# A change to a kernel

A Trainium2 kernel in Tile. Each change is traced through the code before it is run; then its result is given, and at the end why.

## The inputs

From the reference program:

~~~python
kernel_name = 'mk_adaln_d1_jaxref_r4_bb4f68'
~~~

The reference program's inputs, by name, type and shape:

~~~text
L0_attn_x: float32 [8, 2048, 256]
L0_attn_Wq: float32 [256, 1024]
L0_attn_Wk: float32 [256, 1024]
L0_attn_Wv: float32 [256, 1024]
L0_attn_Wo: float32 [1024, 256]
L0_attn_Wa: float32 [256, 16]
L0_attn_ba: float32 [16]
L0_ffn_gate_W: float32 [256, 8]
L0_ffn_gate_b: float32 [8]
L0_ffn_expert_W: float32 [8, 256, 256]
L0_ffn_expert_b: float32 [8, 256]
L0_c: float32 [8, 256]
L0_wmod: float32 [256, 1536]
~~~

## The kernel

This version passes the check below.

~~~python
from contextlib import ExitStack
import concourse.bass as bass
import concourse.tile as tile
from concourse import mybir
from concourse.masks import make_identity
from concourse._compat import with_exitstack
F32 = mybir.dt.float32
AF = mybir.ActivationFunctionType
ALU = mybir.AluOpType
AX = mybir.AxisListType
P = 128
C = 128
G = 2
GT = G * C
DH = 64
LN_EPS = 1e-5
ATTN_EPS = 1e-6
DECAY_SHIFT = 2.0
W_MIN = 0.1
SCORE_MIN = 1e-4
TOP_K = 2
@with_exitstack
def adaln_block_kernel(
    ctx: ExitStack,
    tc: tile.TileContext,
    x: bass.AP,
    wq: bass.AP,
    wk: bass.AP,
    wv: bass.AP,
    wo: bass.AP,
    wa: bass.AP,
    ba: bass.AP,
    gate_w: bass.AP,
    gate_b: bass.AP,
    expert_w: bass.AP,
    expert_b: bass.AP,
    c: bass.AP,
    wmod: bass.AP,
    out: bass.AP,
):
    nc = tc.nc
    B, N, D = x.shape
    F = wq.shape[1]
    H = F // DH
    NP = H // 2
    KD = D // P
    E = gate_w.shape[1]
    NG = N // GT
    cpool = ctx.enter_context(tc.tile_pool(name="cpool", bufs=1))
    psum = ctx.enter_context(tc.tile_pool(name="psum", bufs=2, space=bass.MemoryType.PSUM))
    dram = ctx.enter_context(tc.tile_pool(name="dram", bufs=3, space=bass.MemoryType.DRAM))
    def mm_tile(name):
        return psum.tile([P, 512], F32, tag="mm", name=name, bufs=3)
    def sm_tile(name):
        return psum.tile([P, 4, C], F32, tag="sm", name=name, bufs=2)
    def sc_tile(name):
        return psum.tile([P, 4, C], F32, tag="sc", name=name, bufs=3)
    nc.scalar.preload_act_table_set("natural_log_exp_and_others")
    ident = cpool.tile([P, P], F32, tag="ident", name="ident")
    make_identity(nc, ident)
    ones = cpool.tile([P, P], F32, tag="ones", name="ones")
    nc.gpsimd.memset(ones, 1.0)
    sel = cpool.tile([P, 2, 32], F32, tag="sel", name="sel")
    nc.gpsimd.memset(sel, 0.0)
    for u in range(2):
        for q in range(2):
            nc.gpsimd.memset(sel[q * DH : (q + 1) * DH, u, 2 * q + u : 2 * q + u + 1], 1.0)
    firsts = cpool.tile([P, G, E], F32, tag="firsts", name="firsts")
    for e in range(E):
        nc.vector.memset(firsts[:, :, e : e + 1], float(E - e))
    c_sb = cpool.tile([B, D], F32, tag="c_sb", name="c_sb")
    nc.sync.dma_start(out=c_sb, in_=c)
    wgate_sb = cpool.tile([P, KD, 2, D], F32, tag="wgate_sb", name="wgate_sb")
    wmod_v = wmod.rearrange("(k p) (n s d) -> p k n s d", p=P, n=2, d=D)
    for k in range(KD):
        nc.scalar.dma_start(out=wgate_sb[:, k], in_=wmod_v[:, k, :, 2, :])
    def weights(ap, cols, name, eng):
        t = cpool.tile([P, ap.shape[0] // P, cols], F32, tag=name, name=name)
        eng.dma_start(out=t, in_=ap.rearrange("(k p) f -> p k f", p=P))
        return t
    silu = cpool.tile([B, D], F32, tag="silu", name="silu")
    nc.vector.tensor_scalar(silu, c_sb, -80.0, None, ALU.max)
    nc.scalar.activation(silu, silu, AF.Exp, scale=-1.0)
    nc.vector.tensor_scalar(silu, silu, 1.0, None, ALU.add)
    nc.vector.reciprocal(silu, silu)
    nc.vector.tensor_mul(silu, silu, c_sb)
    pt = mm_tile("pt_silu")
    for k in range(KD):
        nc.tensor.transpose(pt[:, k * B : (k + 1) * B], silu[:, k * P : (k + 1) * P], ident[:B, :B])
    siluT = cpool.tile([P, KD, B], F32, tag="siluT", name="siluT")
    nc.vector.tensor_copy(siluT.rearrange("p k b -> p (k b)"), pt[:, : KD * B])
    modT = {}
    with tc.tile_pool(name="early", bufs=1) as early:
        wmod_sb = early.tile([P, KD, 4, D], F32, tag="wmod_sb", name="wmod_sb")
        for n in range(2):
            for k in range(KD):
                nc.scalar.dma_start(
                    out=wmod_sb[:, k, 2 * n : 2 * n + 2, :], in_=wmod_v[:, k, n, 0:2, :]
                )
        pm = mm_tile("pm_mod")
        for n, which in enumerate((0, 1, 3, 4)):
            t = cpool.tile([P, KD, B], F32, tag=f"modT{which}", name=f"modT{which}")
            modT[which] = t
            for half in range(KD):
                col = (n * KD + half) * B
                for k in range(KD):
                    nc.tensor.matmul(
                        pm[:, col : col + B],
                        wmod_sb[:, k, n, half * P : (half + 1) * P],
                        siluT[:, k, :],
                        start=(k == 0),
                        stop=(k == KD - 1),
                    )
            nc.vector.tensor_scalar(
                t.rearrange("p k b -> p (k b)"),
                pm[:, n * KD * B : (n + 1) * KD * B],
                float(n % 2),
                None,
                ALU.add,
            )
    wk2 = ctx.enter_context(tc.tile_pool(name="wk2", bufs=2))
    def load_x(b, g):
        xt = wk2.tile([P, G, D], F32, tag="xt", name=f"xt_{b}_{g}", bufs=4)
        nc.sync.dma_start(
            out=xt, in_=x[b, g * GT : (g + 1) * GT, :].rearrange("(c p) d -> p c d", p=P)
        )
        return xt
    wa_raw = weights(wa, H, "wa_raw", nc.scalar)
    wa_sb = cpool.tile([P, KD, 32], F32, tag="wa_sb", name="wa_sb")
    nc.gpsimd.memset(wa_sb, 0.0)
    bias_a = cpool.tile([G * 32, 1], F32, tag="bias_a", name="bias_a")
    nc.gpsimd.memset(bias_a, 0.0)
    for k in range(KD):
        nc.vector.tensor_copy(
            wa_sb[:, k, :H].rearrange("p (q j) -> p q j", q=2),
            wa_raw[:, k, :].rearrange("p (j q) -> p q j", q=2),
        )
    for r in range(2 * G):
        row = (r // 2) * 32 + (r % 2) * NP
        nc.sync.dma_start(
            out=bias_a[row : row + NP, :],
            in_=ba.rearrange("(j q o) -> q j o", q=2, o=1)[r % 2],
        )
    wq_sb = weights(wq, F, "wq_sb", nc.sync)
    wk_sb = weights(wk, F, "wk_sb", nc.scalar)
    wv_sb = weights(wv, F, "wv_sb", nc.sync)
    wo_sb = weights(wo, D, "wo_sb", nc.scalar)
    gate_sb = weights(gate_w, E, "gate_sb", nc.scalar)
    gateb_sb = cpool.tile([P, E], F32, tag="gateb_sb", name="gateb_sb")
    nc.sync.dma_start(out=gateb_sb, in_=gate_b.partition_broadcast(P))
    ew_sb = cpool.tile([P, KD, E, D], F32, tag="ew_sb", name="ew_sb")
    for k in range(KD):
        (nc.sync, nc.scalar)[k % 2].dma_start(
            out=ew_sb[:, k], in_=expert_w[:, k * P : (k + 1) * P, :].rearrange("e p f -> p e f")
        )
    eb_sb = cpool.tile([E, D], F32, tag="eb_sb", name="eb_sb")
    nc.sync.dma_start(out=eb_sb, in_=expert_b)
    nc.vector.tensor_scalar(bias_a, bias_a, DECAY_SHIFT, None, ALU.add)
    def gates(b):
        col = wk2.tile([P, KD, P], F32, tag="gcol", name=f"gcol_{b}", bufs=1)
        nc.gpsimd.tensor_copy(col, siluT[:, :, b : b + 1].to_broadcast([P, KD, P]))
        pg = mm_tile(f"pg_{b}")
        for n in range(2):
            for k in range(KD):
                nc.tensor.matmul(
                    pg[:, n * D : (n + 1) * D],
                    col[:, k, :],
                    wgate_sb[:, k, n, :],
                    start=(k == 0),
                    stop=(k == KD - 1),
                )
        sign = wk2.tile([P, 2 * D], F32, tag="low", name=f"gsign_{b}")
        nc.vector.tensor_scalar(sign, pg, 0.0, 2.0, ALU.is_ge, ALU.mult)
        ab = wk2.tile([P, 2 * D], F32, tag="low", name=f"gabs_{b}")
        nc.scalar.activation(ab, pg, AF.Abs)
        nc.vector.tensor_scalar(ab, ab, 0.25, None, ALU.max)
        gt = wk2.tile([P, 2 * D], F32, tag="gt", name=f"gt_{b}", bufs=2)
        nc.vector.scalar_tensor_tensor(gt, sign, 1.0, ab, ALU.subtract, ALU.mult)
        nc.vector.tensor_scalar(gt[:, D:], gt[:, D:], 1.0 / TOP_K, None, ALU.mult)
        return gt.rearrange("p (n d) -> p n d", n=2)
    def norm_stats(sides, tag):
        k = len(sides)
        mv = wk2.tile([P, 2 * G, 2], F32, tag="mv", name=f"mv_{tag}")
        for i, xt in enumerate(sides):
            for ch in range(G):
                st = wk2.tile([P, 6], F32, tag="st", name=f"st_{tag}_{i}_{ch}", bufs=4)
                nc.vector.bn_stats(st, xt[:, ch, :])
                nc.vector.bn_aggr(mv[:, i * G + ch, :], st)
        v = wk2.tile([P, 2 * G], F32, tag="lnv", name=f"lnv_{tag}")
        y = wk2.tile([P, 2 * G], F32, tag="lny", name=f"lny_{tag}")
        n = k * G
        nc.vector.tensor_scalar(v[:, :n], mv[:, :n, 1], LN_EPS, None, ALU.add)
        nc.scalar.activation(y[:, :n], v[:, :n], AF.Ln)
        nc.scalar.activation(y[:, :n], y[:, :n], AF.Exp, scale=-0.5)
        return sides, mv, v, y, n
    def norm_rows(stats, tag):
        sides, mv, v, y, n = stats
        t = wk2.tile([P, 2 * G], F32, tag="lnt", name=f"lnt_{tag}")
        nc.vector.tensor_mul(t[:, :n], v[:, :n], y[:, :n])
        nc.vector.tensor_mul(t[:, :n], t[:, :n], y[:, :n])
        nc.vector.tensor_scalar(t[:, :n], t[:, :n], -0.5, 1.5, ALU.mult, ALU.add)
        nc.vector.tensor_mul(y[:, :n], y[:, :n], t[:, :n])
        rows = []
        for i, xt in enumerate(sides):
            rows.append([])
            for ch in range(G):
                r = wk2.tile([P, D], F32, tag="lnn", name=f"lnn_{tag}_{i}_{ch}", bufs=4)
                at = i * G + ch
                nc.vector.tensor_scalar(
                    r, xt[:, ch, :], mv[:, at, 0:1], y[:, at : at + 1], ALU.subtract, ALU.mult
                )
                rows[-1].append(r)
        return rows
    def modulated(rows, b, shift, scale, tag):
        pn = mm_tile(f"pn_{tag}")
        for ch in range(G):
            for half in range(KD):
                nc.tensor.transpose(
                    pn[:, half * GT + ch * C : half * GT + (ch + 1) * C],
                    rows[ch][:, half * P : (half + 1) * P],
                    ident,
                )
        hT = wk2.tile([P, KD, GT], F32, tag=f"hT{shift}", name=f"hT_{tag}")
        for half in range(KD):
            nc.scalar.activation(
                hT[:, half, :],
                pn[:, half * GT : (half + 1) * GT],
                AF.Identity,
                bias=modT[shift][:, half, b : b + 1],
                scale=modT[scale][:, half, b : b + 1],
            )
        return hT
    def project(hT, nm, tag):
        w = wq_sb if nm == "q" else wk_sb
        r = wk2.tile([P, NP, GT], F32, tag=f"{nm}T", name=f"{nm}T_{tag}")
        yield r
        for jj in range(0, NP, 2):
            pp = mm_tile(f"p{nm}_{tag}_{jj}")
            for j in range(2):
                for k in range(KD):
                    nc.tensor.matmul(
                        pp[:, j * GT : (j + 1) * GT],
                        w[:, k, (jj + j) * P : (jj + j + 1) * P],
                        hT[:, k, :],
                        start=(k == 0),
                        stop=(k == KD - 1),
                    )
            low = wk2.tile([P, 2 * GT], F32, tag="low", name=f"low{nm}_{tag}_{jj}", bufs=2)
            high = r[:, jj : jj + 2, :].rearrange("p j t -> p (j t)")
            nc.scalar.activation(low, pp, AF.Relu, scale=-1.0)
            nc.scalar.activation(low, low, AF.Exp, scale=-1.0)
            nc.vector.scalar_tensor_tensor(high, pp, 0.0, low, ALU.max, ALU.add)
            yield
    R2 = G * 32
    def decays(hT, tag):
        pa = mm_tile(f"pa_{tag}")
        for k in range(KD):
            for ch in range(G):
                nc.tensor.matmul(
                    pa[ch * 32 : (ch + 1) * 32, :C],
                    wa_sb[:, k, :],
                    hT[:, k, ch * C : (ch + 1) * C],
                    start=(k == 0),
                    stop=(k == KD - 1),
                )
        y = wk2.tile([R2, C], F32, tag="ay", name=f"ay_{tag}", bufs=1)
        nc.vector.tensor_scalar(y, pa[:R2, :C], bias_a, 0.0, ALU.add, ALU.min)
        e = wk2.tile([R2, C], F32, tag="ae", name=f"ae_{tag}", bufs=1)
        nc.scalar.activation(e, pa[:R2, :C], AF.Abs, bias=bias_a)
        nc.scalar.activation(e, e, AF.Exp, scale=-1.0)
        nc.scalar.activation(e, e, AF.Ln, bias=1.0)
        nc.vector.tensor_sub(e, e, y)
        le = wk2.tile([R2, 2, C], F32, tag="le", name=f"le_{tag}", bufs=2)
        nc.vector.tensor_tensor_scan(le[:, 0, :], ones[:R2, :C], e, 0.0, ALU.mult, ALU.add)
        nc.scalar.activation(le[:, 1, :], le[:, 0, :], AF.Exp, scale=-1.0)
        led = dram.tile([2, R2, C], F32, tag="led", name=f"led_{tag}")
        nc.sync.dma_start(out=led.rearrange("n r t -> r n t"), in_=le)
        left = wk2.tile([R2, C], F32, tag="left", name=f"left_{tag}", bufs=1)
        nc.vector.tensor_scalar(left, le[:, 0, :], le[:, 0, C - 1 : C], None, ALU.subtract)
        nc.scalar.activation(left, left, AF.Exp)
        a = wk2.tile([R2, C], F32, tag="aa", name=f"aa_{tag}", bufs=1)
        nc.scalar.activation(a, e, AF.Exp, scale=-1.0)
        ad = dram.tile([H, G, C], F32, tag="ad", name=f"ad_{tag}")
        for ch in range(G):
            nc.sync.dma_start(out=ad[:, ch, :], in_=a[ch * 32 : ch * 32 + H, :])
        return le, left, led, ad
    def by_token(le, left, tag):
        pc = mm_tile(f"pc_{tag}")
        nc.tensor.transpose(pc[:, :R2], le[:, 0, :], ident[:R2, :R2])
        nc.tensor.transpose(pc[:, R2 : 2 * R2], left, ident[:R2, :R2])
        lt = wk2.tile([P, 2, G, 32], F32, tag="lt", name=f"lt_{tag}")
        nc.vector.tensor_copy(lt.rearrange("p n c r -> p (n c r)"), pc[:, : 2 * R2])
        return lt
    def spread_pairs(dst, src):
        for q in range(2):
            nc.sync.dma_start(
                out=dst[q * DH : (q + 1) * DH],
                in_=src[q * NP : (q + 1) * NP].partition_broadcast(DH),
            )
    def chunk_decays(led, lt, ch, tag):
        dec = wk2.tile([P, H, C], F32, tag="dec", name=f"dec_{tag}", bufs=2)
        nc.sync.dma_start(out=dec, in_=led[0, ch * 32 : ch * 32 + H, :].partition_broadcast(P))
        el = wk2.tile([P, NP, C], F32, tag="el", name=f"el_{tag}", bufs=2)
        spread_pairs(el, led[1, ch * 32 : ch * 32 + H, :])
        yield dec, el
        nc.gpsimd.affine_select(
            out=dec, in_=dec, compare_op=ALU.is_ge, fill=1e30, base=0,
            pattern=[[0, H], [1, C]], channel_multiplier=-1,
        )
        for h in range(H):
            nc.scalar.activation(
                dec[:, h, :], dec[:, h, :], AF.Exp, scale=-1.0, bias=lt[:, 0, ch, h : h + 1]
            )
            if h % 4 == 3:
                yield
    def key_sums(kT, ad, z, tag):
        at = wk2.tile([P, NP, GT], F32, tag="at", name=f"at_{tag}", bufs=1)
        spread_pairs(at, ad.rearrange("h c t -> h (c t)"))
        zz = wk2.tile([P, NP, GT], F32, tag="zz", name=f"zz_{tag}", bufs=1)
        z_new = wk2.tile([P, NP], F32, tag="z", name=f"z_{tag}")
        yield zz, z_new
        for j in range(NP):
            nc.vector.tensor_tensor_scan(
                zz[:, j, :],
                at[:, j, :],
                kT[:, j, :],
                0.0 if z is None else z[:, j : j + 1],
                ALU.mult,
                ALU.add,
            )
            if j % 2:
                nc.vector.tensor_copy(z_new[:, j - 1 : j + 1], zz[:, j - 1 : j + 1, GT - 1])
                yield
    def denominators(qT, zz, tag):
        pd = mm_tile(f"pd_{tag}")
        for u in range(2):
            for g in range(4):
                nc.tensor.matmul(
                    pd[g * 32 : (g + 1) * 32, :GT],
                    sel[:, u, :],
                    zz[:, 2 * g + u, :],
                    start=(u == 0),
                    stop=(u == 1),
                )
        rd = wk2.tile([P, GT], F32, tag="rd", name=f"rd_{tag}", bufs=1)
        nc.vector.tensor_scalar(rd, pd[:, :GT], ATTN_EPS, None, ALU.add)
        nc.vector.reciprocal(rd, rd)
        rdd = dram.tile([P, GT], F32, tag="rdd", name=f"rdd_{tag}")
        nc.sync.dma_start(out=rdd, in_=rd)
        rbs = []
        for ch in range(G):
            rb = wk2.tile([P, NP, C], F32, tag="rb", name=f"rb_{tag}_{ch}", bufs=2)
            for q in range(2):
                for u in range(2):
                    nc.sync.dma_start(
                        out=rb.rearrange("p (g u) t -> p g u t", u=2)[
                            q * DH : (q + 1) * DH, :, u, :
                        ],
                        in_=rdd.rearrange("(g r) t -> r g t", g=4)[
                            2 * q + u, :, ch * C : (ch + 1) * C
                        ].partition_broadcast(DH),
                    )
            rbs.append(rb)
        return rbs
    class Chunk:
        def __init__(self, cur, ch, S, last, gt, tag):
            self.xt, self.hT, self.qT, self.kT, self.lt = (
                cur.xt, cur.hT, cur.qT, cur.kT, cur.lt
            )
            self.dec, self.el = cur.dec_el[ch]
            self.whole, self.rb = cur.whole[ch], cur.rb[ch]
            self.ch, self.S, self.last, self.gt, self.tag = ch, S, last, gt, tag
            self.tok = slice(ch * C, (ch + 1) * C)
            self.oT = wk2.tile([P, NP, C], F32, tag="oT", name=f"oT_{tag}", bufs=1)
        def scores(self, half):
            sc = [sc_tile(f"sc_{self.tag}_{half}_{q}") for q in range(2)]
            for i in range(4):
                for q in range(2):
                    rows = slice(q * DH, (q + 1) * DH)
                    nc.tensor.matmul(
                        sc[q][:, i, :],
                        self.kT[rows, half * 4 + i, self.tok],
                        self.qT[rows, half * 4 + i, self.tok],
                        start=True,
                        stop=True,
                    )
            for q in range(2):
                w4 = self.dec[:, q * NP + half * 4 : q * NP + half * 4 + 4, :]
                nc.vector.tensor_mul(w4, sc[q], w4)
        def keys(self):
            if self.last:
                return
            self.kd = wk2.tile([P, H, DH], F32, tag="kd", name=f"kd_{self.tag}", bufs=1)
            for i in range(2):
                pk = mm_tile(f"pk_{self.tag}_{i}")
                for j in range(4):
                    nc.tensor.transpose(
                        pk[:, j * P : (j + 1) * P], self.kT[:, i * 4 + j, self.tok], ident
                    )
                nc.vector.tensor_mul(
                    self.kd[:, i * 8 : (i + 1) * 8, :].rearrange("p (j q) d -> p j q d", q=2),
                    pk.rearrange("p (j q d) -> p j q d", q=2, d=DH),
                    self.lt[:, 1, self.ch, :H]
                    .rearrange("p (q j) -> p j q", q=2)[:, i * 4 : i * 4 + 4, :]
                    .unsqueeze(3)
                    .to_broadcast([P, 4, 2, DH]),
                )
        def values(self, i):
            if i == 0:
                self.v = wk2.tile([P, F], F32, tag="v", name=f"v_{self.tag}")
            pv = mm_tile(f"pv_{self.tag}_{i}")
            for k in range(KD):
                nc.tensor.matmul(
                    pv,
                    self.hT[:, k, self.tok],
                    wv_sb[:, k, i * 512 : (i + 1) * 512],
                    start=(k == 0),
                    stop=(k == KD - 1),
                )
            nc.scalar.copy(self.v[:, i * 512 : (i + 1) * 512], pv)
        def outputs(self, half):
            po = sm_tile(f"po_{self.tag}_{half}")
            if self.S is not None:
                for i in range(4):
                    for q in range(2):
                        rows = slice(q * DH, (q + 1) * DH)
                        nc.tensor.matmul(
                            po[rows, i, :],
                            self.S[rows, half * 4 + i, :],
                            self.el[rows, half * 4 + i, :],
                            start=(i == 0),
                            stop=False,
                            skip_group_check=True,
                        )
            for i in range(4):
                for q in range(2):
                    j = half * 4 + i
                    h = 2 * j + q
                    nc.tensor.matmul(
                        po[q * DH : (q + 1) * DH, i, :],
                        self.v[:, h * DH : (h + 1) * DH],
                        self.dec[:, q * NP + j, :],
                        start=(self.S is None and i == 0),
                        stop=True,
                        skip_group_check=True,
                    )
            nc.vector.tensor_mul(
                self.oT[:, half * 4 : half * 4 + 4, :],
                po,
                self.rb[:, half * 4 : half * 4 + 4, :],
            )
        def state(self):
            if self.last:
                return None
            S_new = wk2.tile([P, NP, DH], F32, tag="S", name=f"S_{self.tag}")
            if self.S is not None:
                nc.gpsimd.tensor_mul(
                    S_new, self.S, self.whole.unsqueeze(2).to_broadcast([P, NP, DH])
                )
            ps = sm_tile(f"ps_{self.tag}").rearrange("p i t -> p (i t)").rearrange(
                "p (j d) -> p j d", d=DH
            )
            for j in range(NP):
                for q in range(2):
                    h = 2 * j + q
                    nc.tensor.matmul(
                        ps[q * DH : (q + 1) * DH, j, :],
                        self.kd[:, h, :],
                        self.v[:, h * DH : (h + 1) * DH],
                        start=True,
                        stop=True,
                    )
            if self.S is None:
                nc.vector.tensor_copy(S_new, ps)
            else:
                nc.vector.tensor_add(S_new, ps, S_new)
            return S_new
        def project(self):
            pw = mm_tile(f"pw_{self.tag}")
            for j in range(NP):
                nc.tensor.matmul(
                    pw[:, :D], self.oT[:, j, :], wo_sb[:, j, :], start=(j == 0), stop=(j == NP - 1)
                )
            dx = wk2.tile([P, D], F32, tag="dx", name=f"dx_{self.tag}", bufs=1)
            nc.vector.tensor_mul(dx, pw[:, :D], self.gt[:, 0, :])
            nc.gpsimd.tensor_add(self.xt[:, self.ch, :], self.xt[:, self.ch, :], dx)
    def routing(h2T, tag):
        pg = mm_tile(f"pgate_{tag}")
        for ch in range(G):
            for k in range(KD):
                nc.tensor.matmul(
                    pg[:, ch * E : (ch + 1) * E],
                    h2T[:, k, ch * C : (ch + 1) * C],
                    gate_sb[:, k, :],
                    start=(k == 0),
                    stop=(k == KD - 1),
                )
        def small(nm, cols=E):
            return wk2.tile([P, G, cols], F32, tag=f"r{nm}", name=f"r{nm}_{tag}")
        def wide(ap):
            return ap.to_broadcast([P, G, E])
        p, col, mark, taken, picked = (
            small("p"), small("col", 1), small("mark"), small("taken"), small("picked"),
        )
        nc.vector.tensor_add(
            p,
            pg[:, : G * E].rearrange("p (c e) -> p c e", c=G),
            gateb_sb.unsqueeze(1).to_broadcast([P, G, E]),
        )
        nc.vector.tensor_scalar(p, p, SCORE_MIN, None, ALU.max)
        nc.vector.tensor_reduce(col, p, AX.X, ALU.max)
        nc.vector.tensor_sub(p, p, wide(col))
        nc.scalar.activation(p, p, AF.Exp)
        comb = small("comb")
        yield comb
        nc.vector.tensor_reduce(col, p, AX.X, ALU.add)
        nc.vector.reciprocal(col, col)
        nc.vector.tensor_mul(p, p, wide(col))
        for n in range(TOP_K):
            left = p if n == 0 else mark
            if n:
                nc.vector.scalar_tensor_tensor(mark, picked, -2.0, p, ALU.mult, ALU.add)
            nc.vector.tensor_reduce(col, left, AX.X, ALU.max)
            nc.vector.tensor_tensor(mark, left, wide(col), ALU.is_equal)
            nc.vector.tensor_mul(mark, mark, firsts)
            nc.vector.tensor_reduce(col, mark, AX.X, ALU.max)
            one = picked if n == 0 else taken
            nc.vector.tensor_tensor(one, mark, wide(col), ALU.is_equal)
            if n:
                nc.vector.tensor_add(picked, picked, taken)
            yield
        nc.vector.scalar_tensor_tensor(comb, p, W_MIN, picked, ALU.max, ALU.mult)
        nc.vector.tensor_reduce(col, comb, AX.X, ALU.add)
        nc.vector.reciprocal(col, col)
        nc.vector.tensor_mul(comb, comb, wide(col))
        yield
    def experts(xt, h2T, comb, gt, b, g, tag):
        acc = wk2.tile([P, G, D], F32, tag="acc", name=f"acc_{tag}")
        pt = mm_tile(f"pct_{tag}")
        for ch in range(G):
            nc.tensor.transpose(pt[:E, ch * C : (ch + 1) * C], comb[:, ch, :], ident)
        combT = wk2.tile([E, GT], F32, tag="combT", name=f"combT_{tag}")
        nc.vector.tensor_copy(combT, pt[:E, :GT])
        yield
        pb = mm_tile(f"pb_{tag}")
        for ch in range(G):
            nc.tensor.matmul(
                pb[:, ch * D : (ch + 1) * D],
                combT[:, ch * C : (ch + 1) * C],
                eb_sb,
                start=True,
                stop=True,
            )
        nc.scalar.copy(acc.rearrange("p c d -> p (c d)"), pb)
        yield
        for ch in range(G):
            for ee in range(0, E, 2):
                pz = mm_tile(f"pz_{tag}_{ch}_{ee}")
                for k in range(KD):
                    nc.tensor.matmul(
                        pz,
                        h2T[:, k, ch * C : (ch + 1) * C],
                        ew_sb[:, k, ee : ee + 2, :].rearrange("p e f -> p (e f)"),
                        start=(k == 0),
                        stop=(k == KD - 1),
                    )
                for e in range(2):
                    nc.vector.scalar_tensor_tensor(
                        acc[:, ch, :],
                        pz[:, e * D : (e + 1) * D],
                        comb[:, ch, ee + e : ee + e + 1],
                        acc[:, ch, :],
                        ALU.mult,
                        ALU.add,
                    )
                if ee + 2 == E:
                    nc.gpsimd.tensor_mul(acc[:, ch, :], acc[:, ch, :], gt[:, 1, :])
                    nc.gpsimd.tensor_add(xt[:, ch, :], xt[:, ch, :], acc[:, ch, :])
                if ee + 2 == E and ch == G - 1:
                    nc.sync.dma_start(
                        out=out[b, g * GT : (g + 1) * GT, :].rearrange("(c p) d -> p c d", p=P),
                        in_=xt,
                    )
                yield
    class Group:
        def __init__(self, n):
            self.b, self.g = divmod(n, NG)
            self.tag = f"{self.b}_{self.g}"
            self.xt = load_x(self.b, self.g)
            self.dec_el, self.whole, self.rb = [None] * G, [None] * G, [None] * G
            self.last = self.g == NG - 1
    def advance(gen, k=1):
        for _ in range(k):
            if gen is not None:
                next(gen, None)
    def decayed_queries(x, ch):
        if x.g == 0 and ch == 0:
            return
        el = x.dec_el[ch][1]
        x.whole[ch] = wk2.tile([P, NP], F32, tag="whole", name=f"whole_{x.tag}_{ch}", bufs=3)
        nc.gpsimd.tensor_copy(x.whole[ch], el[:, :, C - 1])
        nc.gpsimd.tensor_mul(el, el, x.qT[:, :, ch * C : (ch + 1) * C])
    total = B * NG
    live = {0: Group(0)}
    live[0].gt = gates(0)
    rows = norm_rows(norm_stats([live[0].xt], "first"), "first")
    S = z = None
    with tc.manual_schedule():
        for n in range(-1, total + 1):
            here, ahead, prev = live.get(n), live.get(n + 1), live.pop(n - 1, None)
            if n + 2 < total:
                live[n + 2] = Group(n + 2)
            kp = qp = dk = zk = ex = rt = None
            c0 = c1 = None
            if here:
                if here.g == 0:
                    S = None
                c0 = Chunk(here, 0, S, False, here.gt, f"{here.tag}_0")
                c0.scores(0)
                c0.keys()
            if ahead:
                ahead.hT = modulated(rows[0], ahead.b, 0, 1, f"a{ahead.tag}")
            if here:
                c0.scores(1)
            if prev:
                prev.h2T = modulated(rows[-1], prev.b, 3, 4, f"f{prev.tag}")
            if here:
                c0.values(0)
                c0.values(1)
            if ahead:
                le, left, led, ad = decays(ahead.hT, ahead.tag)
            if prev:
                rt = routing(prev.h2T, prev.tag)
                comb = next(rt)
            if ahead:
                kp = project(ahead.hT, "k", ahead.tag)
                ahead.kT = next(kp)
                zk = key_sums(ahead.kT, ad, None if ahead.g == 0 else z, ahead.tag)
                zz, z = next(zk)
            advance(kp)
            if here:
                c0.outputs(0)
            advance(rt)
            if here:
                c0.outputs(1)
                S = c0.state()
            advance(rt)
            advance(kp)
            if ahead:
                ahead.lt = by_token(le, left, ahead.tag)
                dk = chunk_decays(led, ahead.lt, 0, f"{ahead.tag}_0")
                ahead.dec_el[0] = next(dk)
            advance(rt)
            if here:
                c0.project()
            advance(kp, 2)
            if prev:
                ex = experts(prev.xt, prev.h2T, comb, prev.gt, prev.b, prev.g, prev.tag)
            if here:
                c1 = Chunk(here, 1, S, here.last, here.gt, f"{here.tag}_1")
                c1.scores(0)
                c1.keys()
            advance(ex)
            advance(dk)
            if here:
                c1.scores(1)
            advance(ex)
            if here:
                c1.values(0)
            advance(zk)
            if here:
                c1.values(1)
            advance(dk)
            advance(zk)
            if ahead:
                qp = project(ahead.hT, "q", ahead.tag)
                ahead.qT = next(qp)
            for jj in range(4):
                advance(qp)
                advance(dk, jj % 2)
                if jj >= 2:
                    advance(zk)
                if ahead:
                    nc.gpsimd.tensor_mul(
                        zz[:, 2 * jj : 2 * jj + 2, :],
                        zz[:, 2 * jj : 2 * jj + 2, :],
                        ahead.qT[:, 2 * jj : 2 * jj + 2, :],
                    )
                if here and jj == 1:
                    c1.outputs(0)
                    c1.outputs(1)
                    S = c1.state()
            if ahead:
                decayed_queries(ahead, 0)
                dk = chunk_decays(led, ahead.lt, 1, f"{ahead.tag}_1")
                ahead.dec_el[1] = next(dk)
            if here:
                c1.project()
            advance(ex, 2)
            if n + 2 < total and n + 2 > 0:
                far = live[n + 2]
                far.gt = gates(far.b) if far.g == 0 else live[n + 1].gt
            after = [live[n + 2].xt] if n + 2 < total else []
            if here:
                after.append(here.xt)
            if after:
                stats = norm_stats(after, f"s{n}")
            advance(ex, 2)
            if ahead:
                ahead.rb = denominators(ahead.qT, zz, ahead.tag)
                advance(dk)
            for part in range(4):
                if after and part == 2:
                    rows = norm_rows(stats, f"{n}")
                advance(ex)
                advance(dk)
            if ahead:
                decayed_queries(ahead, 1)
_INS = [
    "L0_attn_x", "L0_attn_Wq", "L0_attn_Wk", "L0_attn_Wv", "L0_attn_Wo", "L0_attn_Wa",
    "L0_attn_ba", "L0_ffn_gate_W", "L0_ffn_gate_b", "L0_ffn_expert_W", "L0_ffn_expert_b",
    "L0_c", "L0_wmod",
]
_OUTS = [((8, 2048, 256), "float32")]
def kernel(**inputs):
    import numpy as _np
    import concourse.bacc as _bacc
    import concourse.tile as _tile
    from concourse import mybir as _mybir
    from concourse.bass_utils import run_bass_kernel_spmd as _run
    nc = _bacc.Bacc("TRN2", target_bir_lowering=False, num_devices=1)
    arrays, args = {}, []
    for name in _INS:
        a = _np.ascontiguousarray(inputs[name])
        arrays[f"in_{name}_dram"] = a
        args.append(
            nc.dram_tensor(
                f"in_{name}_dram", a.shape, _mybir.dt.from_np(a.dtype), kind="ExternalInput"
            ).ap()
        )
    for i, (shape, dtype) in enumerate(_OUTS):
        dt = _mybir.dt.from_np(_np.dtype(dtype))
        args.append(nc.dram_tensor(f"out_{i}_dram", shape, dt, kind="ExternalOutput").ap())
    with _tile.TileContext(nc) as tc:
        adaln_block_kernel(tc, *args)
    r = _run(nc, [arrays], core_ids=[0])
    return r.results[0]["out_0_dram"]
~~~

## The check

Each version is built for the chip and then run in the instruction-level simulator with its race detector on. The run must end, and the outputs must be finite and agree with the reference within bounds. A version can fail by a data race, a semaphore race, a deadlock, NaN or inf, wrong values, a read of memory that it has not written, or a refusal by the build. The simulator fills memory that was never written with NaN and refuses most reads of bytes that still belong to an earlier tile. Tile gives a tile its slot at its first write; tiles of one tag take their slots in the order in which the code first writes them, while other ready work may be reordered; a deadlock over slots is found when the kernel is built.

## Change 1, to the kernel above

~~~diff
--- before.py
+++ after.py
@@ -144,7 +144,17 @@
     wq_sb = weights(wq, F, "wq_sb", nc.sync)
     wk_sb = weights(wk, F, "wk_sb", nc.scalar)
     wv_sb = weights(wv, F, "wv_sb", nc.sync)
-    wo_sb = weights(wo, D, "wo_sb", nc.scalar)
+    wo_sb = cpool.tile([P, NP, D], F32, tag="wo_sb", name="wo_sb")
+    wo_v = wo.rearrange("(g u q p) f -> u q p g f", u=2, q=2, p=DH)
+    for u in range(2):
+        for q in range(2):
+            half = q ^ u
+            nc.scalar.dma_start(
+                out=wo_sb[half * DH : (half + 1) * DH].rearrange("p (g u) f -> p g u f", u=2)[
+                    :, :, u, :
+                ],
+                in_=wo_v[u, q],
+            )
     gate_sb = weights(gate_w, E, "gate_sb", nc.scalar)
     gateb_sb = cpool.tile([P, E], F32, tag="gateb_sb", name="gateb_sb")
     nc.sync.dma_start(out=gateb_sb, in_=gate_b.partition_broadcast(P))
@@ -352,9 +362,10 @@
             rb = wk2.tile([P, NP, C], F32, tag="rb", name=f"rb_{tag}_{ch}", bufs=2)
             for q in range(2):
                 for u in range(2):
+                    half = q ^ u
                     nc.sync.dma_start(
                         out=rb.rearrange("p (g u) t -> p g u t", u=2)[
-                            q * DH : (q + 1) * DH, :, u, :
+                            half * DH : (half + 1) * DH, :, u, :
                         ],
                         in_=rdd.rearrange("(g r) t -> r g t", g=4)[
                             2 * q + u, :, ch * C : (ch + 1) * C
@@ -418,37 +429,41 @@
                     stop=(k == KD - 1),
                 )
             nc.scalar.copy(self.v[:, i * 512 : (i + 1) * 512], pv)
-        def outputs(self, half):
-            po = sm_tile(f"po_{self.tag}_{half}")
-            if self.S is not None:
-                for i in range(4):
+        def from_state(self):
+            self.po = [sm_tile(f"po_{self.tag}_{u}") for u in range(2)]
+            if self.S is None:
+                return
+            for i in range(NP // 2):
+                for u in range(2):
                     for q in range(2):
                         rows = slice(q * DH, (q + 1) * DH)
+                        to = slice((q ^ u) * DH, ((q ^ u) + 1) * DH)
                         nc.tensor.matmul(
-                            po[rows, i, :],
-                            self.S[rows, half * 4 + i, :],
-                            self.el[rows, half * 4 + i, :],
+                            self.po[u][to, i, :],
+                            self.S[rows, 2 * i + u, :],
+                            self.el[rows, 2 * i + u, :],
                             start=(i == 0),
                             stop=False,
                             skip_group_check=True,
                         )
-            for i in range(4):
-                for q in range(2):
-                    j = half * 4 + i
+        def outputs(self, u):
+            po = self.po[u]
+            for i in range(NP // 2):
+                for half in range(2):
+                    j = 2 * i + u
+                    q = half ^ u
                     h = 2 * j + q
                     nc.tensor.matmul(
-                        po[q * DH : (q + 1) * DH, i, :],
+                        po[half * DH : (half + 1) * DH, i, :],
                         self.v[:, h * DH : (h + 1) * DH],
                         self.dec[:, q * NP + j, :],
                         start=(self.S is None and i == 0),
                         stop=True,
                         skip_group_check=True,
                     )
-            nc.vector.tensor_mul(
-                self.oT[:, half * 4 : half * 4 + 4, :],
-                po,
-                self.rb[:, half * 4 : half * 4 + 4, :],
-            )
+            def pairs(t):
+                return t.rearrange("p (g u) t -> p g u t", u=2)[:, :, u, :]
+            nc.vector.tensor_mul(pairs(self.oT), po, pairs(self.rb))
         def state(self):
             if self.last:
                 return None
@@ -639,6 +654,7 @@
                 zz, z = next(zk)
             advance(kp)
             if here:
+                c0.from_state()
                 c0.outputs(0)
             advance(rt)
             if here:
@@ -687,6 +703,7 @@
                         ahead.qT[:, 2 * jj : 2 * jj + 2, :],
                     )
                 if here and jj == 1:
+                    c1.from_state()
                     c1.outputs(0)
                     c1.outputs(1)
                     S = c1.state()
~~~

### Trace

1. The hunks in order.
 - `wo_sb`: one DMA through `weights` becomes four DMAs on the scalar queue. The tag is still `wo_sb` in `cpool`, with shape [128, NP, D], written by partition half and pair parity u.
 - `rb`: the destination half of each spread DMA changes from q to `q ^ u`. The source row `2 * q + u` stays.
 - `from_state`: a new method that makes both "sm" PSUM tiles `po[0]`, `po[1]` and issues all state matmuls, with output half `q ^ u`.
 - `outputs(u)`: now takes pairs j = 2i+u instead of half*4+i, writes output half with q = half ^ u, and evacuates into strided `oT` pairs.
 - Two call sites add `c0.from_state()` and `c1.from_state()`.

2. Sizes. `values` uses two blocks of 512, so F = 1024. The output shape gives D = 256. Then H = 16, NP = 8 and KD = 2. `wo_sb` needs 8*256*4 = 8192 bytes per partition, the same as before, so SBUF does not grow. PSUM tags are unchanged: mm 3, sm 2 and sc 3 banks, which makes 8.

3. `wo_sb` indices. `"(g u q p) f -> u q p g f"` with u = 2, q = 2, p = 64 gives g = 1024/256 = 4. The source row is ((2g+u)*2+q)*64+p = j*128 + q*64 + p for j = 2g+u.
 - The source `wo_v[u, q]` is [64, 4, 256]. The destination half, rearranged to [64, 4, 2, 256] and indexed at u, is [64, 4, 256]. The shapes agree.
 - Coverage: (u,q) = (0,0) goes to half 0, (0,1) to half 1, (1,0) to half 1 and (1,1) to half 0. Each half gets both parities exactly once, so no byte of `wo_sb` is left unwritten.
 - Partitions come from dim 0 alone on the SBUF side, as the Trainium skill's SBUF page requires. The rows are 1 KiB runs, 64*4 of them, far below any descriptor limit.

4. Does `oT` match `wo_sb`? `oT[half*64+d, 2i+u]` receives head h = 2j+q with q = half ^ u, taken from `self.v[:, h * DH : (h + 1) * DH]` and `self.dec[:, q * NP + j, :]`. `wo_sb[half*64+p, j]` holds row j*128+q*64+p with half = q ^ u, the same q.
 - First trip, u=0, i=0, half=0: j=0, q=0, h=0, wo rows 0..63.
 - Middle, u=1, i=1, half=0: j=3, q=1, h=7, wo rows 3*128+64 = 448..511 = 7*64. They agree.
 - Last, u=1, i=3, half=1: j=7, q=0, h=14, wo rows 896..959 = 14*64. They agree.
 The sum over j in `project` contracts matching rows.

5. Does `rb` match? In `denominators`, `sel[:, u, :]` puts the sum over partition half q into column 2q+u of group g, for pair 2g+u. So rdd row g*32+2q+u belongs to pair j = 2g+u, half q. The DMA puts it at `rb` half q ^ u, pair 2g+u, the place where `oT` holds that head. For u=1, q=0, source row 1 of each group goes to partitions 64..127. Both q cover both halves, so `rb` is fully written.

6. State operands. `S` is produced by `state`, which is untouched: `ps[q * DH : (q + 1) * DH, j, :]`, so S keeps head 2j+q at half q. `el` is spread by q and multiplied by `qT`, also by q. `from_state` reads `self.S[rows, 2 * i + u, :]` and `self.el[rows, 2 * i + u, :]` with rows at q, and writes half q ^ u. `outputs(u)` adds head 2j+q at half = q ^ u. The two contributions meet at the same address, `po[u][half, i, :]`.

7. Are the operands legal? For u=1, q=0 both operands start at partition 0 and the output at 64; for q=1 the operands start at 64 and the output at 0. K is 64 and M is 64. The Trainium skill's TensorE page takes the row of the tile from the operands' start and the column from the output's start, at 0/32/64/96, and lets rows and columns compose. An off-diagonal 64x64 tile is therefore addressable.

8. Can two row tiles collide in a PSUM bank? Per i the order is po0 (row 0, col 0), po0 (row 64, col 64), po1 (row 0, col 64), po1 (row 64, col 0).
 - Bank po0 partitions 0–63 receive only row tile 0 in this phase and 64–127 only row tile 64. In po1 it is 0–63 only from row tile 64 and 64–127 only from row tile 0.
 - The Trainium skill's PSUM page reports the measured row-tile error for one bank × quadrant. The quadrants here are disjoint within each bank.
 - The tiling guide it quotes is stricter, forbidding different row tiles in one bank at once. The former diagonal pair already put rows 0 and 64 into one bank, so the pairing inside a bank does not become new.
 - The later K=128 matmuls use every row, so they share row groups with every 64-row tile ahead of them. The TensorE page says that MATMULs start and complete in order.

9. `has_written`. Each 64-partition output is two whole quadrants. In each bank and half, i=0 has start and i=1..3 do not; they write fresh columns whose bits were just cleared, so they overwrite. Then `outputs` uses start False when S exists, and each column adds. With S None, i=0 of each half starts and the rest overwrite fresh columns. Could the interleaving of u let one start clear another group's bits? po0 and po1 are separate banks, and each half's start is the first write there. That question closes.

10. Slots of "sm", two deep. With S present, `from_state` first writes po0 and then po1 before any evacuation. That needs both earlier sm tiles released: the previous `ps` is freed by its `tensor_copy` or `tensor_add`, and the previous `po` by its multiply, all issued earlier. No instruction needed for those releases stands behind the new matmuls. Then `state`'s `ps` takes po0's slot after the multiply of `outputs(0)`. With S None, first writes come in `outputs(0)` and `outputs(1)`, again po0 then po1. No cycle appears.

11. Lifetimes of `el` and S. `c0.from_state()` sits just before `c0.outputs(0)`, ahead of `chunk_decays` for the next group, whose `el` takes the old slot. `c1.from_state()` follows `c0.state()`, which gave S. All reads of `el` now come earlier than before, so slot reuse is no tighter.

12. Evacuation. `pairs(self.oT)`, `po` and `pairs(self.rb)` are all [128, 4, 128]. Only one input is PSUM, and the output is fp32 SBUF. u = 0 and 1 cover all eight pairs before `project` reads `oT`.

13. Weighing. The riskiest new access is the off-diagonal state matmul into `po[1]`. It closes on `to = slice((q ^ u) * DH, ((q ^ u) + 1) * DH)`, which keeps one row tile per bank half, and on the same `q ^ u` in `wo_sb` and `rb`. No fault was found, so the forecast is a pass, with a small residue for the tile position and the bank check.

Verdict before the run: it passes the check (chance of passing: 88 in 100).

### Result

The version passed the check. It also gave the right result on a Trainium2 chip.

## Why change 1 passed

A near version failed with a data race:

~~~text
PsumBankConflict: PSUM bank conflict (core 0): PE WRITE(po_0_0_1_0_717) and the earlier PE WRITE(po_0_0_1_0_717) both use PSUM bank 7, partitions 64-95, and nothing orders them: the earlier instruction is PE instruction #204 and engine PE is only synchronized with PE instructions through #192. PSUM collision: two Tensor Engine matmuls from different row tiles (stationary operands at SBUF partitions 64 and 0, tiling mode 64x64) write the same PSUM bank quadrant (partitions 64-127 and 64-127) without ordering. The PE array runs different row tiles of one tiling mode concurrently; on trn2 this is NRT error 1004 (PSUM_COLLISION) at 4 or more fp32 columns per matmul and silently wrong sums at 1-2 [cut]
~~~

From that version to this one:

~~~diff
--- before.py
+++ after.py
@@ -430,26 +430,30 @@
                 )
             nc.scalar.copy(self.v[:, i * 512 : (i + 1) * 512], pv)
-        def outputs(self, half):
-            po = sm_tile(f"po_{self.tag}_{half}")
-            if self.S is not None:
-                for i in range(4):
+        def from_state(self):
+            self.po = [sm_tile(f"po_{self.tag}_{u}") for u in range(2)]
+            if self.S is None:
+                return
+            for i in range(NP // 2):
+                for u in range(2):
                     for q in range(2):
                         rows = slice(q * DH, (q + 1) * DH)
-                        to = q ^ (i & 1)
+                        to = slice((q ^ u) * DH, ((q ^ u) + 1) * DH)
                         nc.tensor.matmul(
-                            po[to * DH : (to + 1) * DH, i, :],
-                            self.S[rows, half * 4 + i, :],
-                            self.el[rows, half * 4 + i, :],
+                            self.po[u][to, i, :],
+                            self.S[rows, 2 * i + u, :],
+                            self.el[rows, 2 * i + u, :],
                             start=(i == 0),
                             stop=False,
                             skip_group_check=True,
                         )
-            for i in range(4):
-                for to in range(2):
-                    j = half * 4 + i
-                    q = to ^ (i & 1)
+        def outputs(self, u):
+            po = self.po[u]
+            for i in range(NP // 2):
+                for half in range(2):
+                    j = 2 * i + u
+                    q = half ^ u
                     h = 2 * j + q
                     nc.tensor.matmul(
-                        po[to * DH : (to + 1) * DH, i, :],
+                        po[half * DH : (half + 1) * DH, i, :],
                         self.v[:, h * DH : (h + 1) * DH],
                         self.dec[:, q * NP + j, :],
@@ -458,9 +462,7 @@
                         skip_group_check=True,
                     )
-            nc.vector.tensor_mul(
-                self.oT[:, half * 4 : half * 4 + 4, :],
-                po,
-                self.rb[:, half * 4 : half * 4 + 4, :],
-            )
+            def pairs(t):
+                return t.rearrange("p (g u) t -> p g u t", u=2)[:, :, u, :]
+            nc.vector.tensor_mul(pairs(self.oT), po, pairs(self.rb))
         def state(self):
             if self.last:
@@ -653,4 +655,5 @@
             advance(kp)
             if here:
+                c0.from_state()
                 c0.outputs(0)
             advance(rt)
@@ -701,4 +704,5 @@
                     )
                 if here and jj == 1:
+                    c1.from_state()
                     c1.outputs(0)
                     c1.outputs(1)
~~~

The change was riskiest in the state matmuls. They contract over 64 rows, from SBUF partition 0 or 64, and now write the opposite output half for odd pairs. The PSUM page gives the rule: two TensorE writes from different row tiles of one tiling mode into one bank × quadrant, unordered, raise a collision.

The near version used `to = q ^ (i & 1)` inside one tile. At i = 0, q = 1 the stationary operand sits at 64 and writes partitions 64-127; at i = 1, q = 0 it sits at 0 and writes the same partitions of the same bank. Its message names exactly that: operands at 64 and 0, both on 64-127, tile `po_0_0_1_0`, the first chunk with a state.

Here `to = slice((q ^ u) * DH, ((q ^ u) + 1) * DH)` depends on u, and u also selects the bank in `self.po[u][to, i, :]`. So `po[0]` takes row 0 on half 0 and row 64 on half 1, and `po[1]` the reverse, for every i. The K = 128 value matmuls reach each half from a full-height tile.

The data stay matched because `wo_sb` and `rb` use the same `q ^ u` as `oT`.

The trace in hindsight. Step 8 decided it: it listed row tile and output half per bank and found one row tile for each bank half. Step 11 has a false sentence: "All reads of `el` now come earlier than before". Pairs 0 to 3 are still read by the first 8 state matmuls at the same place; only pairs 4 to 7 moved ahead of the first half's value matmuls. No read came later, so its closing holds. The guide's stricter wording in step 8, and the off-diagonal tile position in step 7, are settled for this pattern by the correct chip result; the simulator pass alone would not settle them.

To carry over. When matmuls with a 64-row contraction are sent to a swapped output half, list the stationary operand's start partition for every write to each bank × quadrant: unordered writes of one tiling mode there must share one row tile.
